# A change to a kernel

A Trainium2 kernel in raw Bass. Each change is traced through the code before it is run; then its result is given, and at the end why.

## The inputs

From the reference program:

~~~python
kernel_name = 'mk_decoder_preln_d2_seqx_r8_a07fb5'
~~~

The reference program's inputs, by name, type and shape:

~~~text
x: float32 [1, 1024, 128]
ctx_768: float32 [1, 6404, 96]
L0_attn_w_q: float32 [128, 128]
L0_attn_w_k: float32 [128, 128]
L0_attn_w_v: float32 [128, 128]
L0_attn_w_o: float32 [128, 128]
L0_xattn_wq: float32 [128, 128]
L0_xattn_bq: float32 [128]
L0_xattn_wk: float32 [96, 128]
L0_xattn_bk: float32 [128]
L0_xattn_wv: float32 [96, 128]
L0_xattn_bv: float32 [128]
L0_xattn_wo: float32 [128, 128]
L0_xattn_bo: float32 [128]
L0_ffn_rw1: float32 [128, 512]
L0_ffn_rb1: float32 [512]
L0_ffn_rw2: float32 [512, 8]
L0_ffn_rb2: float32 [8]
L0_ffn_W1: float32 [8, 128, 512]
L0_ffn_b1: float32 [8, 512]
L0_ffn_W2: float32 [8, 512, 128]
L0_ffn_b2: float32 [8, 128]
L1_attn_Wq: float32 [128, 128]
L1_attn_bq: float32 [128]
L1_attn_Wdown: float32 [128, 32]
L1_attn_bdown: float32 [32]
L1_attn_Wup: float32 [32, 256]
L1_attn_bup: float32 [256]
L1_attn_Wout: float32 [128, 128]
L1_attn_bout: float32 [128]
L1_xattn_w_q: float32 [128, 1024]
L1_xattn_w_kv: float32 [96, 2048]
L1_xattn_w_out: float32 [1024, 128]
L1_xattn_b_out: float32 [128]
L1_ffn_Wg: float32 [128, 8]
L1_ffn_bg: float32 [8]
L1_ffn_W1: float32 [8, 128, 512]
L1_ffn_W2: float32 [8, 512, 128]
L1_ffn_W3: float32 [8, 128, 512]
~~~

## The kernel

This version passes the check below. Parts that the changes do not touch are left out, as marked.

~~~python
from contextlib import ExitStack
import numpy as np
import concourse.bass as bass
from concourse import mybir
from concourse.alu_op_type import AluOpType as ALU
F32, BF16, F32R = mybir.dt.float32, mybir.dt.bfloat16, mybir.dt.float32r
ACT = mybir.ActivationFunctionType
AX = mybir.AxisListType.X
P = 128
T, D = 1024, 128
TT = T // P
HALF = 512
HALVES = T // HALF
HEADS, DH = 16, D // 16
NCTX, DC = 6404, 96
KT = -(-NCTX // P)
NPAD = KT * P
# ... lines 18 to 22 left out
PARTS = 3
# ... lines 24 to 41 left out
    def sem(self, name):
        self.sems.append(self.nc.alloc_semaphore(name=f"{self.prefix}_{name}"))
        return self.sems[-1]
def chained(engine, sem):
    count = [0]
    def step(instruction):
        count[0] += 1
        instruction.then_inc(sem, 1)
        engine.wait_ge(sem, count[0])
# ... lines 51 to 53 left out
def layernorm(nc, name, x, xn, xnT, ident, PS, loads=None):
    with ExitStack() as stack:
# ... lines 56 to 70 left out
        def _(dve):
            step = chained(dve, chain)
            step(dve.tensor_reduce(stat[:, :], x[:, :, :], AX, ALU.add))
# ... lines 74 to 77 left out
            step(dve.tensor_reduce(var[:, :], square[:, :, :], AX, ALU.add))
# ... lines 79 to 98 left out
        def _(act):
            act.wait_ge(turned, 2)
            act.activation(xnT[:, HALF:T], PS[:, 1, :], ACT.Copy).then_inc(copied, 1)
def small_heads(nc, name, PS, ident, fold, keysT, krows, nkeys, wk, wv, qsrcT, wq, bq, kparts, qparts, Vall, Kst, Qm, Qs,
                Vst, O, masks, clear=None, spare=None):
    scale = 1.0 / float(np.sqrt(DH))
    causal = masks is not None
    NT = -(-nkeys // P)
    NCH = -(-nkeys // HALF)
    PIECE = 4
    PIECES = -(-NCH // PIECE)
    PAIRS = HEADS // 2
    UNITS = PAIRS * HALVES
    QT = HALF // P
    RING, PV, SIDE, BANKS, STAGE = 3, 4, 5, 3, 3
    LOADS = 16 * 2 * len(PRODUCTS)
    fills = [("q", f * HALF, HALF) for f in range(HALVES)]
    fills += [("k", c, min(HALF, NT * P - c)) for c in range(0, NT * P, HALF)]
    VBANKS = -(-NT // 4)
    OUT = 4
# ... lines 119 to 125 stand in the diff
            for qt in range(QT):
                end = (n % HALVES * QT + qt + 1) * P if causal else nkeys
                if c * HALF < end:
                    items.append(("m", n, c, qt, min(HALF, end - c * HALF)))
        return items
    steps, base, ebase = [], [0], [0]
    for n in range(UNITS):
# ... lines 133 to 140 left out
    maxima = [item for n in range(UNITS) for item in items_of(n)]
    ends = [len([i for i in maxima if i[1] <= n]) for n in range(UNITS)]
    taken = ends[0] + lead(0)
    first = maxima[:ends[0]] + [("t", 0)] + maxima[ends[0]:taken]
    plan, turned = [], 1
    for j in range(STEPS):
        n, i = steps[j][0], j - base[steps[j][0]]
        count = base[n + 1] - base[n]
        before = ends[n] + lead(n)
        goal = ends[n + 1] + lead(n + 1) if n + 1 < UNITS else len(maxima)
        goal = max(taken, min(len(maxima), before + -(-(goal - before) * (i + 1) // count)))
        items = []
        while taken < goal:
            items.append(maxima[taken])
# ... lines 155 to 158 left out
        if turned < UNITS and taken == len(maxima) and (causal or turned == n + 1 and i >= count - 4):
            items.append(("t", turned))
            turned += 1
        if n >= 1 and i == 1:
            items.append(("o", n - 1))
        plan.append(items)
    last_items = [("o", UNITS - 1)]
    order = first + [item for items in plan for item in items] + last_items
# ... lines 167 to 174 stand in the diff
    joined_up_to = [len([i for i in joined if i[1] <= n]) for n in range(UNITS)]
    banks, user, waits, freed = {}, {}, {}, {}
    n_dve = n_neg = at = 0
    for k, item in enumerate(order):
        need = 2 if item[0] == "m" else 1
        if k < len(first):
            mine = [(at + i) % 8 for i in range(need)]
        else:
            mine = [SIDE + (at + i) % BANKS for i in range(need)]
        if k == len(first) - 1:
            last_of_first = dict(user)
            last_of_first.update({b: (item, i) for i, b in enumerate(mine)})
            at = 0
        else:
            at += need
        banks[item] = mine
# ... lines 191 to 197 stand in the diff
                else:
                    n_dve += 1
                    freed[item, s] = ("dve", n_dve)
        elif item[0] == "o":
            n_dve += 1
            freed[item, 0] = ("dve", n_dve)
        else:
            n_neg += 2
            freed[item, 0] = ("neg", n_neg)
    dve_of_unit = [max(c for (i, s), (who, c) in freed.items() if i[0] == "m" and i[1] == n and who == "dve")
                   for n in range(UNITS)]
    def cols(n):
        return slice(n % HALVES * HALF, (n % HALVES + 1) * HALF)
    def place(n):
        return n // (2 * HALVES), n // HALVES % 2
    def first_column(n, kt, par, i):
        at = kt * P - n % HALVES * HALF
        return 0 if not causal or at < 0 or (par == 1 and i == 0) else at
    masked_items = [item for item in maxima if causal and item[2] * HALF + item[4] == item[1] % HALVES * HALF +
                    (item[3] + 1) * P]
    masked_number = {item: i for i, item in enumerate(masked_items)}
    reduced_up_to = [2 * len([i for i in masked_items if i[1] <= n and i[4] > P]) for n in range(UNITS)]
    masked_up_to, count = [], 0
    for n, kts in steps:
        count += len([kt for kt in kts if causal and kt * P >= n % HALVES * HALF])
        masked_up_to.append(count)
    with ExitStack() as stack:
        m = Mem(nc, stack, name)
        prob = m.sb("prob", [P, RING, 2, 2, HALF])
        room = prob[:, :, :, :, :].rearrange("p a b c n -> p (a b c) n")
# ... lines 228 to 233 stand in the diff
        if causal:
            masked_scores = m.sb("masked_scores", [P, 2, P])
        top = m.sb("top", [P, QT, P])
        heads_out = m.sb("heads_out", [P, HALF])
        inv = m.sb("inv", [P, QT, 2])
        filled, biased_ok, part1, rest1 = m.sem("filled"), m.sem("biased_ok"), m.sem("part1"), m.sem("rest1")
        part2, part3 = m.sem("part2"), m.sem("part3")
        out = [m.sem(f"out{b}") for b in range(OUT)]
# ... lines 242 to 244 left out
        first_loaded = [m.sem(f"first_loaded{i}") for i in range(PIECES)]
        k_loaded = [m.sem("k_loaded0"), m.sem("k_loaded1")]
        qm_loaded, qs_loaded = [m.sem("qm_loaded0"), m.sem("qm_loaded1")], [m.sem("qs_loaded0"), m.sem("qs_loaded1")]
        max_scored, dve_freed, top_ready = m.sem("max_scored"), m.sem("dve_freed"), m.sem("top_ready")
        tile_copied, tile_ahead, tile_joined, run_taken = (
            m.sem("tile_copied"), m.sem("tile_ahead"), m.sem("tile_joined"), m.sem("run_taken"))
        top_turned, negated = m.sem("top_turned"), m.sem("negated")
        scored, exped, pv_done = m.sem("scored"), m.sem("exped"), m.sem("pv_done")
        masked, reduced = m.sem("masked"), m.sem("reduced")
        out_copied, out_turned, inverted = m.sem("out_copied"), m.sem("out_turned"), m.sem("inverted")
        block = stack.enter_context(nc.Block())
        def load(engine, dst, src, g, at, part_of, done):
            for i, r in enumerate(ROWS):
                heads = src[PRODUCTS[i][part_of], g * GROUP * DH:(g + 1) * GROUP * DH, at].rearrange(
                    "(a s d) n -> s d a n", s=2, d=DH)
                for s in range(2):
# ... lines 261 to 284 stand in the diff
                if g >= 2:
                    sp.wait_ge(scored, ebase[2 * HALVES * (g - 1)])
                load(sp, Qm, qparts, g, slice(0, T), 1, qm_loaded[g % 2])
                load(sp, Kst, kparts, g, slice(0, NT * P), 0, k_loaded[g % 2])
                load(sp, Qs, qparts, g, slice(0, T), 1, qs_loaded[g % 2])
        @block.gpsimd
        def _(pool):
# ... lines 292 to 308 left out
            def join(item):
                if item in join_number:
                    i = join_number[item]
                    pool.wait_ge(tile_copied, copy_number[item] + 1)
                    pool.wait_ge(tile_joined, i)
                    at, now = run[:, :], stage[:, i % STAGE, :]
                    pool.tensor_tensor(now, now, at, ALU.subtract).then_inc(tile_ahead, 1)
                    pool.wait_ge(tile_ahead, 2 * i + 1)
                    pool.tensor_scalar(now, now, 0.0, None, ALU.max).then_inc(tile_ahead, 1)
                    pool.wait_ge(tile_ahead, 2 * i + 2)
                    pool.tensor_tensor(at, at, now, ALU.add).then_inc(tile_joined, 1)
# ... lines 320 to 326 left out
            for j in range(STEPS):
# ... lines 328 to 331 left out
                for par, kt in enumerate(steps[j][1]):
                    diagonal = kt * P - n % HALVES * HALF
                    if causal and diagonal >= 0:
# ... lines 335 to 343 left out
        def _(pe):
            for n, (kind, c, w) in enumerate(fills):
# ... lines 346 to 356 left out
                    for t in range(4 * b, min(NT, 4 * b + 4)):
                        i = pe.matmul(PS[:, 4 + b % 4, (t % 4) * P:(t % 4 + 1) * P], keysT[0:krows, t * P:(t + 1) * P],
                                      wv, start=True, stop=True)
                    i.then_inc(v_filled, 1)
            pe.wait_ge(rest1, len(fills))
            pe.wait_ge(v_by_act, VBANKS // 2)
            pe.wait_ge(v_by_dve, VBANKS - VBANKS // 2)
# ... lines 364 to 370 stand in the diff
                for before in waits[item]:
                    wait_freed(*before)
                if item[0] == "m":
                    c, qt, w = item[2:]
                    if qt == 0 and c == 0:
                        pe.wait_ge(qm_loaded[g % 2], (g // 2 + 1) * LOADS)
                        if g >= 1:
                            pe.wait_ge(k_loaded[g % 2], (g // 2 + g % 2) * LOADS)
                    if qt == 0 and g == 0 and c % PIECE == 0:
                        pe.wait_ge(first_loaded[c // PIECE], LOADS)
                    at = n % HALVES * HALF + qt * P
                    for s in range(2):
                        rows = slice(64 * s, 64 * s + STRIP)
                        i = pe.matmul(PS[:, banks[item][s], 0:w], Qm[rows, g % 2, a, at:at + P],
                                      Kst[rows, g % 2, a, c * HALF:c * HALF + w], start=True, stop=True,
                                      tile_position=(64 * s, 0))
                    i.then_inc(max_scored, 1)
                elif item[0] == "t":
                    pe.wait_ge(top_ready, n + 1)
                    for qt in range(QT):
                        i = pe.transpose(PS[:, banks[item][0], qt * P:(qt + 1) * P], top[:, qt, :], ident[:, :])
                    i.then_inc(top_turned, 1)
                else:
                    pe.wait_ge(out_copied, n + 1)
                    for qt in range(QT):
                        i = pe.matmul(PS[:, banks[item][0], qt * 64:(qt + 1) * 64], heads_out[:, qt * P:(qt + 1) * P],
                                      fold, start=True, stop=True)
                    i.then_inc(out_turned, 1)
            def score(j, par):
# ... lines 400 to 402 left out
                if i == 0 and par == 0:
                    pe.wait_ge(negated, 2 * (n + 1))
# ... lines 405 to 412 left out
                for s in range(2):
                    rows = slice(64 * s, 64 * s + STRIP)
                    i = pe.matmul(PS[:, 2 * (e % 2) + s, lo:HALF], Kst[rows, g % 2, a, kt * P:(kt + 1) * P],
# ... lines 416 to 418 left out
            def weigh(j):
# ... lines 420 to 425 left out
                if i == 0:
                    if n >= 1:
                        pe.wait_ge(out_copied, n)
                    elif PV in last_of_first:
                        wait_freed(*last_of_first[PV])
                    pe.wait_ge(staged, u + 1)
                for par, kt in enumerate(kts):
# ... lines 433 to 455 left out
        def _(act):
            def second(n):
                w = fills[n][2]
                act.wait_ge(rest1, n + 1)
                act.activation(parts[:, n % OUT, 1, 0:w], rest[:, n % 4, 0:w], ACT.Copy).then_inc(part2, 1)
            for n, (kind, c, w) in enumerate(fills):
                act.wait_ge(filled, n + 1)
                if n >= OUT:
                    act.wait_ge(out[n % OUT], 16 * PARTS * (n // OUT))
# ... lines 465 to 468 left out
                source = biased[:, n, 0:w] if kind == "q" else PS[:, n % 4, 0:w]
                act.activation(parts[:, n % OUT, 0, 0:w], source, ACT.Copy).then_inc(part1, 1)
                if n >= 1:
                    second(n - 1)
                b = n - HALVES
                if kind == "k" and b < VBANKS and b % 2:
                    act.wait_ge(v_filled, b + 1)
# ... lines 476 to 484 stand in the diff
                    g, a = place(n)
                    act.wait_ge(top_turned, n + 1)
                    for s in range(2):
# ... lines 488 to 499 stand in the diff
                        if i >= STAGE:
                            act.wait_ge(tile_joined, i - STAGE + 1)
                        to = stage[:, i % STAGE, :]
                    act.activation(to, PS[:, banks[item][1], :], ACT.Copy).then_inc(tile_copied, 1)
            def copy_out(n):
                act.wait_ge(pv_done, base[n + 1])
# ... lines 506 to 511 stand in the diff
                n, kts = steps[j]
                i = j - base[n]
                for par, kt in enumerate(kts):
                    e = number(j, par)
                    lo = first_column(n, kt, par, i)
                    act.wait_ge(scored, e + 1)
# ... lines 518 to 527 left out
        def _(dve):
            def third(n):
                w = fills[n][2]
                dve.wait_ge(part2, n + 1)
                dve.tensor_tensor(parts[:, n % OUT, 2, 0:w], rest[:, n % 4, 0:w], parts[:, n % OUT, 1, 0:w],
                                  ALU.subtract).then_inc(part3, 1)
            dve.memset(top_piece[:, :, :, :], MASKED).then_inc(pieces_set, 1)
            for n, (kind, c, w) in enumerate(fills):
                dve.wait_ge(part1, n + 1)
                if n >= 4:
                    dve.wait_ge(part3, n - 3)
                source = biased[:, n, 0:w] if kind == "q" else PS[:, n % 4, 0:w]
                dve.tensor_tensor(rest[:, n % 4, 0:w], source, parts[:, n % OUT, 0, 0:w],
                                  ALU.subtract).then_inc(rest1, 1)
                if n >= 1:
                    third(n - 1)
                b = n - HALVES
                if kind == "k" and b < VBANKS and b % 2 == 0:
                    dve.wait_ge(v_filled, b + 1)
                    to, of = value_bank(b)
                    dve.tensor_copy(to, of).then_inc(v_by_dve, 1)
# ... lines 549 to 559 stand in the diff
                            if w > P:
                                dve.tensor_reduce(top_piece[:, n % 2, s * QT + qt, c:c + 1],
                                                  PS[:, banks[item][s], 0:w - P], AX, ALU.max).then_inc(reduced, 1)
                            if masked_number[item] >= 1:
                                dve.wait_ge(dve_freed, freed[masked_items[masked_number[item] - 1], s][1])
                            dve.tensor_tensor_reduce(out=masked_scores[:, s, :], in0=PS[:, banks[item][s], w - P:w],
# ... lines 566 to 575 stand in the diff
                    if maximum_number[item] + 1 == ends[n]:
                        dve.wait_ge(dve_freed, dve_of_unit[n])
# ... lines 578 to 584 stand in the diff
                                          top_piece[:, n % 2, :, :].rearrange("p (s t) c -> p s t c", s=2), AX,
                                          ALU.max).then_inc(top_ready, 1)
                elif item[0] == "o":
                    dve.wait_ge(out_turned, n + 1)
                    if n >= 1:
                        dve.wait_ge(dve_freed, freed[("o", n - 1), 0][1])
                    turned_ = PS[:, banks[item][0], 0:QT * 64].rearrange("p (t s c) -> p t s c", t=QT, s=2)
# ... lines 592 to 595 left out
                    to = O[:, n % HALVES * QT:(n % HALVES + 1) * QT, 2 * u * DH:2 * (u + 1) * DH]
                    dve.tensor_tensor(to.rearrange("p t (s d) -> p t s d", d=DH), turned_[:, :, :, 0:DH],
                                      inv[:, :, :].unsqueeze(3).to_broadcast([P, QT, 2, DH]),
                                      ALU.mult).then_inc(dve_freed, 1)
# ... lines 600 to 606 left out
def project_out(nc, name, PS, O, x, w, bias_row, ones_row, ident):
    with ExitStack() as stack:
        m = Mem(nc, stack, name)
        OT = m.sb("OT", [P, T])
# ... lines 611 to 626 left out
        def _(act):
            for b in range(2):
                act.wait_ge(turned, b + 1)
                act.activation(OT[:, b * HALF:(b + 1) * HALF], PS[:, b, :], ACT.Copy).then_inc(copied, 1)
# ... lines 631 to 634 left out
def attend_over_heads(nc, name, PS, xnT, O, A, ones_row, ctxT, values):
# ... lines 636 to 641 left out
    def product(engine, n, buffer, q, k, att, v):
        t = n % TT
        if n < TT:
            return engine.tensor_tensor(buffer.rearrange("p (h g d) -> p h g d", h=HEADS, g=HEADS),
                                        q[:, t, :, :].unsqueeze(2).to_broadcast([P, HEADS, HEADS, DH]),
                                        k[:, t, :, :].unsqueeze(1).to_broadcast([P, HEADS, HEADS, DH]), ALU.mult)
        return engine.tensor_tensor(buffer.rearrange("p (h d g) -> p h d g", h=HEADS, d=DH),
# ... lines 649 to 651 left out
    with ExitStack() as stack:
# ... lines 653 to 656 left out
        latent = m.sb("latent", [LATENT + 1, T])
# ... lines 658 to 675 left out
        def _(sp):
# ... lines 677 to 681 left out
            for i, (c, f) in enumerate(pieces):
# ... lines 683 to 690 left out
        def _(pe):
# ... lines 692 to 709 left out
            for i, (c, kt) in enumerate(tiles):
# ... lines 711 to 715 left out
        def _(act):
# ... lines 717 to 720 left out
            act.activation(flat(raw_q[:, :, :]), flat(PS[:, 2:4, :]), ACT.Copy).then_inc(copied, 1)
            act.wait_ge(filled, 2)
            kv = PS[:, 4:8, :].rearrange("p b (u h c) -> p (b u) h c", u=2, h=HEADS)
            act.activation(raw_k[:, :, :, :], kv[:, :, :, 0:DH], ACT.Copy).then_inc(copied, 1)
            act.activation(v[:, :, :, :], kv[:, :, :, DH:2 * DH], ACT.Copy).then_inc(copied, 1)
            def keep(i):
                c, kt = tiles[i]
                piece = pieces.index((c, kt // 4))
                act.wait_ge(v_filled, i + 1)
                if kt % 4 == 0 and piece >= STAGES:
                    act.wait_ge(v_stored[piece % STAGES], 16 * (piece // STAGES))
                act.activation(stage[:, piece % STAGES, :, kt % 4, :],
                               PS[:, i % 8, :].rearrange("p (q d) -> p q d", q=4), ACT.Copy).then_inc(v_copied, 1)
# ... lines 734 to 740 left out
        def rope(engine, step, dst, src, a, b, done):
# ... lines 742 to 744 left out
            step(engine.tensor_tensor(a, x1, cos, ALU.mult))
            step(engine.tensor_tensor(b, x2, sin, ALU.mult))
            step(engine.tensor_tensor(dst[:, :, :, 0:HQ], a, b, ALU.subtract))
            step(engine.tensor_tensor(a, x1, sin, ALU.mult))
            step(engine.tensor_tensor(b, x2, cos, ALU.mult))
            engine.tensor_tensor(dst[:, :, :, HQ:DH], a, b, ALU.add).then_inc(done, 1)
        @block.gpsimd
        def _(pool):
# ... lines 753 to 758 left out
            for i, n in enumerate(of_pool):
# ... lines 760 to 765 left out
        def _(dve):
# ... lines 767 to 771 left out
            def reduce(n):
# ... lines 773 to 776 left out
                if n in of_pool:
                    i = of_pool.index(n)
                    dve.wait_ge(multiplied, i + 1)
                    dve.tensor_reduce(out, prod[:, i % 2, :].rearrange("p (a c) -> p a c", c=last), AX,
                                      ALU.add).then_inc(reduced, 1)
                else:
                    step(product(dve, n, prod[:, 2, :], q, k, att, v))
                    step(dve.tensor_reduce(out, prod[:, 2, :].rearrange("p (a c) -> p a c", c=last), AX, ALU.add))
# ... lines 785 to 792 left out
            step(dve.tensor_reduce(topr, rows, AX, ALU.max))
# ... lines 794 to 796 left out
            step(dve.tensor_reduce(totr, rows, AX, ALU.add))
# ... lines 798 to 803 left out
def attend_wide_heads(nc, name, PS, ident, ctxT, xn, xnT, x, O, A, ones_row, values):
# ... lines 805 to 807 left out
    MF = -(-NCTX // HALF)
    PAIRS = HEADS // 2
    UNITS = PAIRS * HALVES
    QT = HALF // P
    RING, PV, SIDE, BANKS, QBUFS, VBUFS = 6, 4, 5, 3, 3, 3
    AHEAD = 6
    S_AT, SLICES, SCALE_AT, Y_AT = 7, (11, 15, 19, 23), 25, 30
    STEPS = UNITS * KT
    PSf = PS[:, :, :].rearrange("p a b -> p (a b)")
    maxima = [("m", n, c, qt) for n in range(UNITS) for c in range(MF) for qt in range(QT)]
    PER_UNIT = MF * QT
    first = [("q", 0), ("k", 0, 0), ("q", 1)]
    for c in range(MF):
        first += [("k", 0, c + 1)] if c + 1 < KF else []
        first += maxima[c * QT:(c + 1) * QT]
    first += [("t", 0)]
    tiled, whole, taken, turned = [], [], PER_UNIT, 1
    for j in range(STEPS):
# ... lines 826 to 831 left out
        goal = min(len(maxima), PER_UNIT * (n + 1) + ahead + -(-PER_UNIT * (kt + 1) // KT))
        tiled[-1] += maxima[taken:goal]
        taken = max(taken, goal)
        items = whole[-1]
        if n + 1 < UNITS and turned == n + 1 and taken >= min(len(maxima), PER_UNIT * (n + 2) + 2):
# ... lines 837 to 851 left out
    place, freed = {}, []
    dve_count, negated_count = {}, {}
    hi_count = {}
    FILLS, SLOTS = 2, 3
# ... lines 856 to 858 left out
    for i, item in enumerate(first_fills):
        first_bank[item] = 6 + i % FILLS
        first_user[item] = first_fills[i - FILLS] if i >= FILLS else None
    for i, item in enumerate(first_maxima):
        first_bank[item] = 2 * (i % SLOTS)
        first_user[item] = first_maxima[i - SLOTS] if i >= SLOTS else None
    first_user["t", 0] = [item for item in first_maxima if first_bank[item] == PV][-1]
    copy_number = {item: i for i, item in enumerate(item for item in first_maxima if item[3] > 0)}
    merge_number = {item: i for i, item in enumerate(item for item in copy_number if item[2] > 0)}
    ring_user = [first_user["t", 0], first_fills[-2 + len(first_fills) % 2], first_fills[-1 - len(first_fills) % 2]]
    for item in first:
        if item[0] == "m" and item not in copy_number:
            dve_count[item + (0,)], dve_count[item + (1,)] = len(dve_count) + 1, len(dve_count) + 2
        elif item[0] in ("q", "k"):
            dve_count[item] = len(dve_count) + 1
            hi_count[item] = len(hi_count) + 1
        elif item[0] == "t":
            negated_count[item] = len(negated_count) + 1
    for item in order[len(first):]:
        place[item] = len(freed)
        if item[0] == "m":
            freed += [("dve", len(dve_count) + 1), ("dve", len(dve_count) + 2)]
            dve_count[item + (0,)], dve_count[item + (1,)] = len(dve_count) + 1, len(dve_count) + 2
        elif item[0] in ("t", "s"):
            negated_count[item] = len(negated_count) + 1
            freed.append(("negated", negated_count[item]))
        else:
            dve_count[item] = len(dve_count) + 1
            freed.append(("dve", dve_count[item]))
        if item[0] in ("q", "k"):
            hi_count[item] = len(hi_count) + 1
    filled_count = {item: i + 1 for i, item in enumerate(order)}
# ... lines 891 to 897 left out
    def bank_of(item, s=0):
# ... lines 899 to 901 left out
    def strip(s):
        return slice(s * DH2, (s + 1) * DH2)
    def chunk(f):
        return slice(f * HALF, min(NPAD, (f + 1) * HALF))
    with ExitStack() as stack:
# ... lines 907 to 914 left out
        top_piece, top = m.sb("top_piece", [P, 2, 2 * QT, MF]), m.sb("top", [P, QT, P])
# ... lines 916 to 922 left out
        side_filled, hi_copied, dve_freed = m.sem("side_filled"), m.sem("hi_copied"), m.sem("dve_freed")
        negated, top_ready = m.sem("negated"), m.sem("top_ready")
        run = [prob[:, i, 0, :].bitcast(BF16).rearrange("p (s n) -> p s n", s=2) for i in range(QT - 1)]
        stage = [prob[:, i, 1, :].bitcast(BF16).rearrange("p (s n) -> p s n", s=2) for i in range(SLOTS)]
        pieces_set, tile_copied, tile_merged, run_taken = (
            m.sem("pieces_set"), m.sem("tile_copied"), m.sem("tile_merged"), m.sem("run_taken"))
# ... lines 929 to 935 left out
        def _(pool):
# ... lines 937 to 940 left out
            for g in range(4):
                r = slice(g * 32, g * 32 + 1)
# ... lines 943 to 974 left out
        def _(sp):
            def load_in(p):
                cols = slice(p * P, (p + 1) * P)
                sp.dma_start(wk[:, p % 2, :], A["x1_wk"][:, cols]).then_inc(in_loaded[p % 2], 16)
                sp.dma_start(wq[:, p % 2, :], A["x1_wq"][:, cols]).then_inc(in_loaded[p % 2], 16)
            def load_out(p):
                rows = slice(p * P, (p + 1) * P)
# ... lines 982 to 1003 left out
        def _(pe):
            def wait_first(item):
                if item in copy_number:
                    pe.wait_ge(tile_copied, copy_number[item] + 1)
                elif item is not None:
                    pe.wait_ge(dve_freed, dve_count[item + (1,) if item[0] == "m" else item])
            def wait_place(at):
                if at < BANKS:
                    wait_first(ring_user[at])
                else:
                    who, count = freed[at - BANKS]
                    pe.wait_ge(dve_freed if who == "dve" else negated, count)
            def side(item):
# ... lines 1017 to 1022 left out
                if kind == "m":
                    if not alone:
                        wait_place(place[item] + 1)
                    c, qt = item[2:]
                    p = n // HALVES
                    w = min(HALF, NCTX - c * HALF)
                    if qt == 0:
# ... lines 1030 to 1033 left out
                    for s in range(2):
                        ins = pe.matmul(PS[:, bank_of(item, s), 0:w], q_hi[strip(s), n % QBUFS, qt * P:(qt + 1) * P],
                                        k_hi[strip(s), p % 2, c * HALF:c * HALF + w], start=True, stop=True,
                                        tile_position=(s * DH2, 0))
                elif kind == "t":
                    pe.wait_ge(top_ready, 2 * (n + 1))
                    for qt in range(QT):
                        ins = pe.transpose(PS[:, bank_of(item), qt * P:(qt + 1) * P], top[:, qt, :], ident[:, :])
                elif kind == "q":
# ... lines 1043 to 1047 left out
                elif kind == "k":
# ... lines 1049 to 1054 left out
                elif kind == "s":
# ... lines 1056 to 1059 left out
                else:
                    pe.wait_ge(scaled, n + 1)
                    pe.wait_ge(out_loaded[n // HALVES % 2], 16 * (n // HALVES // 2 + 1))
                    for qt in range(QT):
                        ins = pe.matmul(PS[:, bank_of(item), qt * D:(qt + 1) * D], outU[:, n % 2, qt * P:(qt + 1) * P],
                                        wo[:, n // HALVES % 2, :], start=True, stop=True)
                ins.then_inc(side_filled, 1)
            def score(j):
# ... lines 1068 to 1071 left out
                if kt == 0:
                    pe.wait_ge(dve_freed, dve_count[("q", n)])
                if kt % 4 == 0 and hf == 0:
                    pe.wait_ge(dve_freed, dve_count[("k", p, kt // 4)])
                keys = slice(kt * P, (kt + 1) * P)
# ... lines 1077 to 1080 left out
            def subtract_maxima(j):
                for b in range(2):
                    n, kt = (j + b) // KT, (j + b) % KT
                    if kt == 0:
                        pe.wait_ge(negated, negated_count[("t", n)])
# ... lines 1086 to 1108 left out
            for item in first_maxima[-SLOTS:]:
# ... lines 1110 to 1135 left out
        def _(act):
            def side(item):
                kind, n = item[0], item[1]
                if item in copy_number:
                    c, qt = item[2:]
                    w = min(HALF, NCTX - c * HALF)
                    act.wait_ge(side_filled, filled_count[item])
                    if c == 0:
                        to = run[qt - 1]
                    else:
                        i = merge_number[item]
                        if i >= SLOTS:
                            act.wait_ge(tile_merged, i - SLOTS + 1)
                        to = stage[i % SLOTS]
                    b = first_bank[item]
                    act.activation(to[:, :, 0:w], PS[:, b:b + 2, 0:w], ACT.Copy).then_inc(tile_copied, 1)
# ... lines 1152 to 1154 left out
                if kind == "q":
                    act.activation(q_hi[:, n % QBUFS, :], PS[:, bank_of(item), :], ACT.Copy).then_inc(hi_copied, 1)
                elif kind == "k":
                    c = chunk(item[2])
                    act.activation(k_hi[:, n % 2, c], PS[:, bank_of(item), 0:c.stop - c.start], ACT.Copy
                                   ).then_inc(hi_copied, 1)
                elif kind == "s":
                    if n >= 1:
                        act.wait_ge(scaled, n)
                    act.activation(sums[:, :], PS[:, bank_of(item), :], ACT.Copy).then_inc(negated, 1)
                else:
                    act.activation(minus_max[:, n % 2, :], PS[:, bank_of(item), :], ACT.Copy, scale=-1.0
                                   ).then_inc(negated, 1)
# ... lines 1168 to 1183 left out
        def _(dve):
            def take_top(n):
                pieces = top_piece[:, n % 2, :, :].rearrange("p (s t) c -> p t s c", s=2)
                for g in range(2):
                    dve.tensor_reduce(top[:, :, g * DH2:(g + 1) * DH2].rearrange("p t (s r) -> p t s r", s=2)
                                      [:, :, :, 0], pieces, AX, ALU.max).then_inc(top_ready, 1)
            def side(item):
                kind, n = item[0], item[1]
                if item in copy_number:
                    c, qt = item[2:]
# ... lines 1194 to 1196 left out
                    i = merge_number[item]
                    dve.wait_ge(tile_copied, copy_number[item] + 1)
                    if c >= 2:
                        dve.wait_ge(tile_merged, i - (QT - 1) + 1)
                    now = run[qt - 1][:, :, 0:w]
                    dve.tensor_tensor(now, now, stage[i % SLOTS][:, :, 0:w], ALU.max).then_inc(tile_merged, 1)
                    if c == MF - 1:
                        dve.wait_ge(tile_merged, i + 1)
                        dve.wait_ge(pieces_set, 1)
                        dve.tensor_reduce(top_piece[:, 0, :, :].rearrange("p (s t) c -> p s t c", s=2)[:, :, qt, 0],
                                          run[qt - 1], AX, ALU.max).then_inc(run_taken, 1)
                    if (c, qt) == (MF - 1, QT - 1):
                        dve.wait_ge(run_taken, QT - 1)
                        dve.wait_ge(dve_freed, dve_count["m", 0, MF - 1, 0, 1])
                        take_top(n)
                elif kind == "m":
                    c, qt = item[2:]
                    w = min(HALF, NCTX - c * HALF)
                    dve.wait_ge(side_filled, filled_count[item])
                    for s in range(2):
                        dve.tensor_reduce(top_piece[:, n % 2, s * QT + qt, c:c + 1], PS[:, bank_of(item, s), 0:w], AX,
                                          ALU.max).then_inc(dve_freed, 1)
                    if (c, qt) == (MF - 1, QT - 1):
                        dve.wait_ge(dve_freed, dve_count[item + (1,)])
# ... lines 1221 to 1223 left out
                elif kind == "q":
                    dve.wait_ge(hi_copied, hi_count[item])
                    dve.tensor_tensor(q_lo[:, n % QBUFS, :], PS[:, bank_of(item), :], q_hi[:, n % QBUFS, :].bitcast(F32),
                                      ALU.subtract).then_inc(dve_freed, 1)
                elif kind == "k":
                    c = chunk(item[2])
                    dve.wait_ge(hi_copied, hi_count[item])
                    dve.tensor_tensor(k_lo[:, n % 2, c], PS[:, bank_of(item), 0:c.stop - c.start],
                                      k_hi[:, n % 2, c].bitcast(F32), ALU.subtract).then_inc(dve_freed, 1)
                elif kind == "y":
                    dve.wait_ge(side_filled, filled_count[item])
                    if n >= 1:
                        dve.wait_ge(dve_freed, dve_count[("y", n - 1)])
                    rows = flat(x[:, n % HALVES * QT:(n % HALVES + 1) * QT, :])
                    dve.tensor_tensor(rows, rows, PS[:, bank_of(item), :], ALU.add).then_inc(dve_freed, 1)
            def invert(n, i):
                dve.wait_ge(negated, negated_count[("s", n)])
                piece = slice(i * HALF // len(SLICES), (i + 1) * HALF // len(SLICES))
                dve.reciprocal(sums[:, piece], sums[:, piece]).then_inc(inverted, 1)
# ... lines 1243 to 1247 left out
            dve.memset(top_piece[:, 0, :, :], MASKED).then_inc(pieces_set, 1)
# ... lines 1249 to 1251 left out
            def add(j):
                n, kt = j // KT, j % KT
                dve.wait_ge(exped, j + 1)
                now = prob[:, j % RING, :, :]
                if kt == 7:
                    if n >= 1:
                        dve.wait_ge(folded, n)
                    dve.tensor_copy(total_dve, now).then_inc(dve_summed, 1)
                else:
                    dve.wait_ge(dve_summed, sum_count[j] - 1)
                    dve.tensor_tensor(total_dve, total_dve, now, ALU.add).then_inc(dve_summed, 1)
# ... lines 1263 to 1281 left out
            dve.wait_ge(dve_freed, dve_count[last_items[-1]])
            dve.tensor_tensor(flat(x[:, :, :]), flat(x[:, :, :]), flat(PS[:, 0:2, :]), ALU.add).then_inc(bias_added, 1)
def experts(nc, name, PS, ident, xn, xnT, x, A, ones_row, second):
# ... lines 1285 to 1287 left out
    def half(hf):
        return slice(hf * HALF, (hf + 1) * HALF)
    with ExitStack() as stack:
# ... lines 1291 to 1423 left out
        def _(act):
# ... lines 1425 to 1446 left out
            act.activation(gatesT[:, :], flat(PS[0:EXPERTS, 2:4, :]), ACT.Copy).then_inc(gates_copied, 1)
# ... lines 1448 to 1450 left out
            act.activation(outT[:, half(1)], PS[:, 1, :], ACT.Copy).then_inc(out_copied, 1)
# ... lines 1452 to 1511 left out
def decoder(nc, A, out):
    with ExitStack() as stack:
        m = Mem(nc, stack, "k")
        PS = stack.enter_context(nc.psum_tensor("PS", [P, 8, HALF], F32))
        x, xn, xnT = m.sb("x", [P, TT, D]), m.sb("xn", [P, TT, D]), m.sb("xnT", [P, T])
        O = m.sb("O", [P, TT, D])
# ... lines 1518 to 1521 left out
        kparts = nc.dram_tensor("kparts", (PARTS, P, NPAD), BF16, kind="Internal").ap()
        qparts = nc.dram_tensor("qparts", (PARTS, P, T), BF16, kind="Internal").ap()
# ... lines 1524 to 1681 left out
~~~

## The check

Each version is built for the chip and then run in the instruction-level simulator with its race detector on. The run must end, and the outputs must be finite and agree with the reference within bounds. A version can fail by a data race, a semaphore race, a deadlock, NaN or inf, wrong values, a read of memory that it has not written, or a refusal by the build. The simulator fills memory that was never written with NaN and refuses most reads of bytes that still belong to an earlier tile.

## Change 1, to the kernel above

~~~diff
--- before.py
+++ after.py
@@ -119,7 +119,7 @@
     def tiles_of(n):
         return (n % HALVES + 1) * QT if causal else NT
     def lead(n):
-        return min(12, 4 + 4 * n) if causal else 10
+        return min(12, 4 + 4 * n) if causal else (6 if n >= 1 else 0)
     def items_of(n):
         items = []
         for c in range(NCH):
@@ -167,8 +167,13 @@
     assert [i for i in order if i[0] == "m"] == maxima and turned == UNITS
     maximum_number = {item: i for i, item in enumerate(maxima)}
     def is_copied(item, s):
-        return not causal and item[0] == "m" and s == 1 and item[3] == QT - 1 and item[2] < NCH - 2
+        return (not causal and item[0] == "m" and item[1] >= 1 and s == 1 and item[3] == QT - 1 and
+                item[2] < NCH - 2)
     copied = [item for item in maxima if is_copied(item, 1)]
+    pairs = [] if causal else [item for item in maxima if item[1] == 0 and item[3] > 0]
+    pair_number = {item: i for i, item in enumerate(pairs)}
+    merge_number = {item: i for i, item in enumerate(item for item in pairs if item[2] > 0)}
+    SLOTS = 3
     copy_number = {item: i for i, item in enumerate(copied)}
     joined = [item for item in copied if item[2] > 0]
     join_number = {item: i for i, item in enumerate(joined)}
@@ -191,7 +196,10 @@
         waits[item] = [user[b] for b in mine if b in user]
         for i, b in enumerate(mine):
             user[b] = (item, i)
-        if item[0] == "m":
+        if item in pair_number:
+            for s in range(2):
+                freed[item, s] = ("pair", pair_number[item] + 1)
+        elif item[0] == "m":
             for s in range(2):
                 if is_copied(item, s):
                     freed[item, s] = ("act", copy_number[item] + 1)
@@ -228,6 +236,9 @@
         rest, biased = room[:, 0:4, :], room[:, 4:6, :]
         parts = room[:, 6:12, :].bitcast(BF16).rearrange("p a (b n) -> p (a b) n", n=HALF).rearrange(
             "p (o j) n -> p o j n", j=PARTS)
+        wide_run = [room[:, i, :].bitcast(BF16).rearrange("p (s n) -> p s n", s=2) for i in range(QT - 1)]
+        wide_stage = [room[:, QT - 1 + i, :].bitcast(BF16).rearrange("p (s n) -> p s n", s=2) for i in range(SLOTS)]
+        pair_copied, pair_merged, wide_taken = m.sem("pair_copied"), m.sem("pair_merged"), m.sem("wide_taken")
         if not causal:
             stage, run = m.sb("stage", [P, STAGE, HALF]), m.sb("run", [P, HALF])
         top_piece = m.sb("top_piece", [P, 2, 2 * QT, NCH + causal])
@@ -261,24 +272,31 @@
                     engine.dma_start(dst[64 * s + r:64 * s + r + DH, g % 2, :, at], heads[s]).then_inc(done, 16)
         def piece(i):
             return slice(i * PIECE * HALF, min(NT * P, (i + 1) * PIECE * HALF))
-        def wait_out(engine):
-            for b in range(OUT):
-                if fills[b::OUT]:
-                    engine.wait_ge(out[b], 16 * PARTS * len(fills[b::OUT]))
         def value_bank(b):
             k = min(4, NT - 4 * b)
             return (Vall[:, 4 * b:4 * b + k, :, 0:DH],
                     PS[:, 4 + b % 4, 0:k * P].rearrange("p (t h d) -> p t h d", t=k, h=HEADS))
         @block.sync
         def _(sp):
+            def wait_fill(n):
+                sp.wait_ge(out[n % OUT], 16 * PARTS * (n // OUT + 1))
             for n, (kind, c, w) in enumerate(fills):
                 sp.wait_ge(part3, n + 1)
                 dst = qparts if kind == "q" else kparts
                 for j in range(PARTS):
                     sp.dma_start(dst[j, :, c:c + w], parts[:, n % OUT, j, 0:w]).then_inc(out[n % OUT], 16)
-            wait_out(sp)
-            load(sp, Qm, qparts, 0, slice(0, T), 1, qm_loaded[0])
-            for i in range(1, PIECES):
+                if n == HALVES + 1:
+                    for i in range(HALVES):
+                        wait_fill(i)
+                    load(sp, Qm, qparts, 0, slice(0, T), 1, qm_loaded[0])
+                if not causal and n >= HALVES + PIECE and (n - HALVES) % PIECE == 1:
+                    i = (n - HALVES) // PIECE - 1
+                    for k in range(HALVES + i * PIECE, HALVES + (i + 1) * PIECE):
+                        wait_fill(k)
+                    load(sp, Kst, kparts, 0, piece(i), 0, first_loaded[i])
+            for n in range(max(0, len(fills) - OUT), len(fills)):
+                wait_fill(n)
+            for i in range(max(0, (len(fills) - HALVES - 2) // PIECE), PIECES):
                 load(sp, Kst, kparts, 0, piece(i), 0, first_loaded[i])
             load(sp, Qs, qparts, 0, slice(0, T), 1, qs_loaded[0])
             for g in range(1, GROUPS):
@@ -364,7 +382,7 @@
             pe.wait_ge(cleared, 1 if clear is None else 1 + CLEARS)
             def wait_freed(item, i):
                 who, count = freed[item, i]
-                pe.wait_ge({"dve": dve_freed, "act": tile_copied, "neg": negated}[who], count)
+                pe.wait_ge({"dve": dve_freed, "act": tile_copied, "neg": negated, "pair": pair_copied}[who], count)
             def take(item):
                 n = item[1]
                 g, a = place(n)
@@ -476,9 +494,6 @@
                     to, of = value_bank(b)
                     act.activation(to, of, ACT.Copy).then_inc(v_by_act, 1)
             second(len(fills) - 1)
-            for n in range(HALVES, min(len(fills), HALVES + PIECE)):
-                act.wait_ge(out[n % OUT], 16 * PARTS * (n // OUT + 1))
-            load(act, Kst, kparts, 0, piece(0), 0, first_loaded[0])
             def side(item):
                 if item[0] == "t":
                     n = item[1]
@@ -488,12 +503,24 @@
                         r = 64 * s + ROW
                         act.activation(Qs[r:r + 1, g % 2, a, cols(n)], PS[r:r + 1, banks[item][0], :], ACT.Copy,
                                        scale=-1.0).then_inc(negated, 1)
+                elif item in pair_number:
+                    c, qt, w = item[2:]
+                    act.wait_ge(max_scored, maximum_number[item] + 1)
+                    if c == 0:
+                        to = wide_run[qt - 1]
+                    else:
+                        i = merge_number[item]
+                        if i >= SLOTS:
+                            act.wait_ge(pair_merged, i - SLOTS + 1)
+                        to = wide_stage[i % SLOTS]
+                    b = banks[item][0]
+                    act.activation(to[:, :, 0:w], PS[:, b:b + 2, 0:w], ACT.Copy).then_inc(pair_copied, 1)
                 elif item in copy_number:
                     n, c = item[1:3]
                     act.wait_ge(max_scored, maximum_number[item] + 1)
                     if c == 0:
-                        if n >= 1:
-                            act.wait_ge(run_taken, n)
+                        if n >= 2:
+                            act.wait_ge(run_taken, n - 1)
                         to = run[:, :]
                     else:
                         i = join_number[item]
@@ -506,6 +533,7 @@
                 if n >= 1:
                     act.wait_ge(out_turned, n)
                 act.activation(heads_out[:, :], PS[:, PV, :], ACT.Copy).then_inc(out_copied, 1)
+            act.wait_ge(part3, len(fills))
             for item in first:
                 side(item)
             for j in range(STEPS):
@@ -549,11 +577,28 @@
             third(len(fills) - 1)
             dve.wait_ge(pieces_set, 1)
             dve.wait_ge(cleared, 1 if clear is None else 1 + CLEARS)
+            def merge(item):
+                c, qt, w = item[2:]
+                if c == 0:
+                    return
+                i = merge_number[item]
+                dve.wait_ge(pair_copied, pair_number[item] + 1)
+                if c >= 2:
+                    dve.wait_ge(pair_merged, i - (QT - 1) + 1)
+                now = wide_run[qt - 1][:, :, 0:w]
+                dve.tensor_tensor(now, now, wide_stage[i % SLOTS][:, :, 0:w], ALU.max).then_inc(pair_merged, 1)
+                if c == NCH - 1:
+                    dve.wait_ge(pair_merged, i + 1)
+                    dve.tensor_reduce(top_piece[:, 0, :, :].rearrange("p (s t) c -> p s t c", s=2)[:, :, qt, 0],
+                                      wide_run[qt - 1], AX, ALU.max).then_inc(wide_taken, 1)
             def take(item):
                 n = item[1]
                 if item[0] == "m":
                     c, qt, w = item[2:]
-                    dve.wait_ge(max_scored, maximum_number[item] + 1)
+                    if item in pair_number:
+                        merge(item)
+                    else:
+                        dve.wait_ge(max_scored, maximum_number[item] + 1)
                     diagonal = causal and c * HALF + w == n % HALVES * HALF + (qt + 1) * P
                     for s in range(2):
                         if diagonal:
@@ -566,10 +611,10 @@
                                                      in1=masks[:, :], scale=1.0, scalar=MASKED, op0=ALU.add, op1=ALU.max,
                                                      accum_out=top_piece[:, n % 2, s * QT + qt, NCH:NCH + 1]
                                                      ).then_inc(dve_freed, 1)
-                        elif not is_copied(item, s):
+                        elif item not in pair_number and not is_copied(item, s):
                             dve.tensor_reduce(top_piece[:, n % 2, s * QT + qt, c:c + 1], PS[:, banks[item][s], 0:w], AX,
                                               ALU.max).then_inc(dve_freed, 1)
-                    if not causal and c == NCH - 1 and qt == 0:
+                    if not causal and n >= 1 and c == NCH - 1 and qt == 0:
                         dve.wait_ge(tile_joined, joined_up_to[n])
                         dve.tensor_reduce(top_piece[:, n % 2, 2 * QT - 1, 0:1], run[:, :], AX,
                                           ALU.max).then_inc(run_taken, 1)
@@ -578,7 +623,8 @@
                         if causal:
                             dve.wait_ge(reduced, reduced_up_to[n])
                         if not causal:
-                            dve.wait_ge(run_taken, n + 1)
+                            dve.wait_ge(run_taken, n)
+                            dve.wait_ge(wide_taken, QT - 1)
                         if n >= 1:
                             dve.wait_ge(top_turned, n)
                         dve.tensor_reduce(top[:, :, :].rearrange("p t (s r) -> p s t r", s=2)[:, :, :, ROW],
~~~

### Trace

1. Hunks in order.
- `lead`: non-causal becomes 0 for n=0 and 6 afterwards, which alters `first`, `plan` and the bank sequence.
- `is_copied` now needs `item[1] >= 1`. New: `pairs`, `pair_number`, `merge_number`, `SLOTS`.
- `freed`: unit 0 items with qt>0 become `("pair", ...)`.
- `wide_run` and `wide_stage` are bf16 views of `room`; three semaphores are new.
- SP: `wait_out` goes; `wait_fill`, an early `Qm` load and early `Kst` pieces arrive.
- PE: `wait_freed` learns "pair".
- ACT: the piece 0 load and its `out` waits go; a pair branch, the `run_taken` shift and a `part3` wait arrive.
- DVE: `merge`, the guarded `run` reduction, and waits on `run_taken` and `wide_taken`.

2. Sizes, cross case (taking nkeys = NCTX = 6404): NT=51, NCH=13, PIECES=4, UNITS=16, fills = 2 q + 13 k = 15. Causal, with 1024 keys: NT=8, NCH=2, PIECES=1, 4 fills.

3. Are a pair's two banks adjacent? With `lead(0)`=0, `first` is 52 maxima followed by ("t",0). Item k takes banks 2k%8 and 2k%8+1, so b is 0, 2, 4 or 6 and `PS[:, b:b+2, 0:w]` is exactly the item's banks. The "t" has at=104, bank 0. It is the last of `first`, and `last_of_first.update` stores (("t",0),0), for which `freed` has an entry. Afterwards bank 4 belongs to item 50 (c=12, qt=2), a pair, so `wait_freed(*last_of_first[PV])` needs the "pair" key, which the edited dictionary has. Items after `first` wait on items 50 and 51 through `waits`, also as pairs.

4. Counts for pairs: 39 of them, 36 merges. (0,1),(0,2),(0,3) go to runs 0..2. (1,1) is merge 0, slot 0; (2,1) is merge 3, and ACT first waits `pair_merged` >= 1, so merge 0 has released slot 0. Merge 35 is (12,3), slot 2, and ACT waits for 33, so merge 32, the slot's former user, is done. DVE waits `pair_copied >= pair_number + 1`; ACT copies in that order, so the run's first copy is covered too. For c>=2 the wait `i - (QT - 1) + 1` = i-2 covers merge i-3, the same run's last update. The same-engine read-after-write therefore has a semaphore, one of the remedies the Trainium skill's VectorE page names.

5. Can PE, ACT and DVE lock up in `first`? PE item k needs item k-4 freed. A pair is freed by ACT, which waits at most for the merge three back, and that needs only earlier copies. A qt=0 item is freed by DVE after `max_scored`. Every edge points backwards in item order, so there is no cycle. The added `act.wait_ge(part3, len(fills))` follows `second(len(fills) - 1)`, which is what DVE's last `third` needs; it too is met.

6. Do the wide views clobber live data? `room` has 12 rows of 512 fp32; a row bitcast to BF16 gives 1024 = 2 x 512. Runs take rows 0..2 and stages rows 3..5, over `rest` (0..3) and `biased` (4..5). Parts stay in 6..11. The last readers of `rest` are `second` on ACT and `third` on DVE; `third` waits `part2`, and ACT waits all 15 `part3`. The readers of `biased` (part1, rest1) come before those in the same chain. So ACT's first write into row 0 is ordered after every read.

7. The other end: ACT's exps write `prob` ring 0 = rows 0..3 and ring 1 = rows 4..7. Each last merge is waited for by `pair_merged >= i + 1` before its reduction, and `wide_taken >= QT - 1` (3) stands before the `top` reduction that raises `top_ready`. PE's "t", ACT's negation, `negated` and then scoring follow. The stage and run reads are thus finished before any exp.

8. The removed `wait_out`, ahead of SP's `Qm` load, kept parts (rows 6..11) from being overwritten early. What covers that now? SP waits fills 11..14: out[3]>=144, out[0], out[1], out[2]>=192, the full totals of all 15 fills. Only then does it issue pieces 2 and 3. PE waits `first_loaded` for c=8 and c=12 before those maxima, so an exp follows all store DMAs. Causal waits fills 0..3, 48 each, then loads piece 0.

9. Is every piece loaded once, after its own stores? The loop condition holds at n=7 (i=0, fills 2..5) and n=11 (i=1, fills 6..9). The tail starts at (15-2-2)//4=2. Piece 0 covers columns 0..2047, which are fills 2..5. Causal starts at 0. `Qm` at n=3 waits fills 0 and 1. All match.

10. Can `wait_fill` be met by the wrong DMAs? At n=7, out[2]>=48 while fill 6 also increments out[2]. Fill 6 could be issued only after `part3` 7, hence after ACT waited out[2]>=48 for n=6 and filled parts; fill 2 alone reached 48. Out[0]>=96 counts only fills 0 and 4, since fill 8 is issued later on SP. At n=11, out[2]>=96 is guarded the same way by fill 10, and out[0]>=144 is 0, 4, 8. No partial count of a later DMA can stand in for an earlier one, the hazard the Trainium skill's DMA page warns of.

11. Does an early load meet a clear of `Kst` or `Qm`? Pool's lines 292 to 308 are left out. The printed SP lines never waited on `cleared`, before or after the change; PE and DVE do. No conflict can be shown from printed lines.

12. Top values. Unit 0, qt>0 writes only column 0 of buffer 0, shape [P,2] from [P,2,512]; columns 1..12 hold MASKED from the memset, after `pieces_set`. Unit 2 reuses buffer 0: every column is rewritten except s=1, qt=3, c 1..10, which are still MASKED. The last chunk has w=260, and the run's remainder keeps earlier maxima. bf16 rounding of a maximum only shifts the subtracted constant, so the softmax ratio holds.

13. `run_taken`: the first increment is in unit 1. DVE waits n (0 at n=0, harmless); ACT before unit n>=2 waits n-1. `joined_up_to[0]`=0 is not used. `dve_of_unit[0]` still has the qt=0 items.

14. Schedule: unit 0's steps take maxima from 52 up to ends[1]+6=110, so all of unit 1 is taken in time. The rule that appends its "t" is in lines 155 to 158, left out; whether 6 suffices there cannot be read. No SBUF is added; operands are PSUM to SBUF on ACT and SBUF only in the DVE merges, both legal.

15. Weighing: no fault is established. The riskiest access is ACT's write into `wide_run` and `wide_stage` over `rest` and `biased`, closed by `act.wait_ge(part3, len(fills))`. Residual doubt sits in the unseen "t" rule and the clears. The forecast is a pass.

Verdict before the run: it passes the check (chance of passing: 83 in 100).

### Result

The version passed the check. It also gave the right result on a Trainium2 chip.

## Why change 1 passed

A near version failed with a data race:

~~~text
RaceCondition: Single-core race (core 0)
WRITE(att1_prob) without proper synchronization with prior op READ(att1_prob) which is DVE instruction #529, but this WRITE is only synchronized with DVE instructions through #528.
Prior Instruction I-15437 : DVE TensorTensor wait:S[att1_part2]>=15 out=[dt.bfloat16@att1_prob_set+10240:[[12288, 128], [1, 384]]] in=[dt.float32@att1_prob_set+1024:[[6144, 128], [1, 384]], dt.bfloat16@att1_prob_set+9728:[[12288, 128], [1, 384]]] op=AluOpType.subtract  update:S[att1_part3]++1
[cut]
~~~

From that version to this one:

~~~diff
--- before.py
+++ after.py
@@ -534,4 +534,5 @@
                     act.wait_ge(out_turned, n)
                 act.activation(heads_out[:, :], PS[:, PV, :], ACT.Copy).then_inc(out_copied, 1)
+            act.wait_ge(part3, len(fills))
             for item in first:
                 side(item)
~~~

The place most easily broken is unit 0's ACT copy into `wide_run` and `wide_stage`. These are bf16 views of `room` rows 0 to 5, over `rest` and `biased`. The line that keeps it right is `act.wait_ge(part3, len(fills))`, placed before `first`; the near version differs only by lacking it.

Its message names the unordered reader: DVE's subtract, which waits `att1_part2` >= 15, is 384 wide and updates `att1_part3`. That is `third(14)`. Its fp32 input at offset 1024 is row 2 of `rest` (2 x 512, 14 % 4 = 2). The write is cut from the message. It is likely the copy for c=0, qt=3 into `wide_run[2]`, the same row.

Without the line, that copy waits only on `max_scored`. PE's path to it passes `rest1` and `v_by_dve`, which DVE raises before `third(14)`. This fits "only synchronized with DVE instructions through #528", with the read as #529; that #528 is the last value copy is likely.

Items 0 to 3 take fresh banks, so DVE's later work does not hold item 3 back either. With all 15 `part3` increments awaited, the read precedes the write.

The deciding rule, from the message and the code: a write needs a wait that covers the earlier read on the other engine.

The trace in hindsight. Step 6 decided it: it named `third` on DVE as a last reader of `rest` and the 15 `part3` increments as the closure, and the near version's message confirms that read. Step 15 ranked the same access as the riskiest.

Recounting agrees: 39 pairs and 36 merges, bank 0 for ("t",0), out totals of 192, 192, 192 and 144, a last chunk of w=260, and a goal of 110.

Step 11 (the clears) and step 14 (the rule for the "t" items) rested on left-out lines. The pass settles both for the simulator run. The right result on the chip agrees with it but does not prove the order of the clears there.

To carry over. When new scratch is laid over a buffer from an earlier phase, list that buffer's last reader on each engine and find a wait that covers the final read. A wait satisfied through another engine may stop one instruction short.
